# Feed-forward layer norm moved from one tile ahead to two tiles ahead, with the transposes, h split and the GpSimd and Vector prologues rescheduled

A Trainium2 kernel in raw Bass, reviewed for correctness before it was run.

## The reference

~~~python
import numpy as np
import jax
import jax.numpy as jnp
def _softmax(x, axis=-1):
    return jax.nn.softmax(x, axis=axis)
def _gelu(x):
    return jax.nn.gelu(x, approximate=True)
def _silu(x):
    return jax.nn.silu(x)
def _sigmoid(x):
    return jax.nn.sigmoid(x)
def _layernorm(x, axis=-1, eps=1e-05):
    m = jnp.mean(x, axis=axis, keepdims=True)
    v = jnp.var(x, axis=axis, keepdims=True)
    return (x - m) / jnp.sqrt(v + eps)
def _scatter_add(tgt, idx, src, axis=0):
    return tgt.at[idx].add(src)
def _segment_sum(src, seg, n):
    return jax.ops.segment_sum(src, seg, n)
kernel_name = 'mk_macaron_d1_jaxref_r4_1f1334'
def setup_inputs(seed: int=0):
    np.random.seed(seed)
    _w = jnp.asarray
    def _L0_attn_setup():
        import jax, jax.numpy as jnp
        import numpy as np
        B, T, D, N = (8, 512, 256, 64)
        key = jax.random.key(seed)
        ks = jax.random.split(key, 6)
        sD = 1.0 / np.sqrt(D)
        sN = 1.0 / np.sqrt(N)
        return {'x': jax.random.normal(ks[0], (B, T, D), dtype=jnp.float32), 'Wa': jax.random.normal(ks[1], (D, N), dtype=jnp.float32) * sD, 'ba': jnp.zeros((N,), jnp.float32), 'Wb': jax.random.normal(ks[2], (D, N), dtype=jnp.float32) * sD, 'bb': jnp.zeros((N,), jnp.float32), 'Wc': jax.random.normal(ks[3], (D, N), dtype=jnp.float32) * sD, 'bc': jnp.zeros((N,), jnp.float32), 'Wd': jax.random.normal(ks[4], (D, D), dtype=jnp.float32) * sD, 'bd': jnp.zeros((D,), jnp.float32), 'Wy': jax.random.normal(ks[5], (N, D), dtype=jnp.float32) * sN, 'by': jnp.zeros((D,), jnp.float32)}
    _L0_attn_in = _L0_attn_setup()
    def _L0_ffn_setup():
        import jax, jax.numpy as jnp
        import numpy as np
        B, S, H, F, G = (8, 512, 256, 1024, 128)
        EPS = 1e-05
        def _dequant(q, scales, g):
            K, N = q.shape
            w = (q.astype(jnp.float32) - 128.0).reshape(K // g, g, N) * scales[:, None, :]
            return w.reshape(K, N)
        key = jax.random.key(seed)
        ks = jax.random.split(key, 8)
        x = jax.random.normal(ks[0], (B, S, H), dtype=jnp.float32)
        ln_gamma = jnp.ones((H,), jnp.float32)
        ln_beta = jnp.zeros((H,), jnp.float32)
        fc1_q = jax.random.randint(ks[1], (H, F), 0, 64, dtype=jnp.int32)
        fc2_q = jax.random.randint(ks[2], (F, H), 0, 64, dtype=jnp.int32)
        fc1_scales = jax.random.uniform(ks[3], (H // G, F), jnp.float32) * 0.02 + 0.001
        fc2_scales = jax.random.uniform(ks[4], (F // G, H), jnp.float32) * 0.02 + 0.001
        fc1_bias = jax.random.normal(ks[5], (F,), jnp.float32) * 0.02
        fc2_bias = jax.random.normal(ks[6], (H,), jnp.float32) * 0.02
        return {'x': x, 'ln_gamma': ln_gamma, 'ln_beta': ln_beta, 'fc1_q': fc1_q, 'fc1_scales': fc1_scales, 'fc1_bias': fc1_bias, 'fc2_q': fc2_q, 'fc2_scales': fc2_scales, 'fc2_bias': fc2_bias}
    _L0_ffn_in = _L0_ffn_setup()
    _d = {'L0_attn_x': _L0_attn_in['x'], 'L0_attn_Wa': _L0_attn_in['Wa'], 'L0_attn_ba': _L0_attn_in['ba'], 'L0_attn_Wb': _L0_attn_in['Wb'], 'L0_attn_bb': _L0_attn_in['bb'], 'L0_attn_Wc': _L0_attn_in['Wc'], 'L0_attn_bc': _L0_attn_in['bc'], 'L0_attn_Wd': _L0_attn_in['Wd'], 'L0_attn_bd': _L0_attn_in['bd'], 'L0_attn_Wy': _L0_attn_in['Wy'], 'L0_attn_by': _L0_attn_in['by'], 'L0_ffn_ln_gamma': _L0_ffn_in['ln_gamma'], 'L0_ffn_ln_beta': _L0_ffn_in['ln_beta'], 'L0_ffn_fc1_q': _L0_ffn_in['fc1_q'], 'L0_ffn_fc1_scales': _L0_ffn_in['fc1_scales'], 'L0_ffn_fc1_bias': _L0_ffn_in['fc1_bias'], 'L0_ffn_fc2_q': _L0_ffn_in['fc2_q'], 'L0_ffn_fc2_scales': _L0_ffn_in['fc2_scales'], 'L0_ffn_fc2_bias': _L0_ffn_in['fc2_bias']}
    _x0 = _d['L0_attn_x']
    _d['L0_attn_x'] = jax.random.normal(jax.random.fold_in(jax.random.key(seed), 1), (8, 1024, 256), dtype=_x0.dtype)
    del _x0
    return _d
def reference(L0_attn_x, L0_attn_Wa, L0_attn_ba, L0_attn_Wb, L0_attn_bb, L0_attn_Wc, L0_attn_bc, L0_attn_Wd, L0_attn_bd, L0_attn_Wy, L0_attn_by, L0_ffn_ln_gamma, L0_ffn_ln_beta, L0_ffn_fc1_q, L0_ffn_fc1_scales, L0_ffn_fc1_bias, L0_ffn_fc2_q, L0_ffn_fc2_scales, L0_ffn_fc2_bias):
    def _L0_attn_ref(x, Wa, ba, Wb, bb, Wc, bc, Wd, bd, Wy, by):
        import jax, jax.numpy as jnp
        import numpy as np
        B, T, D, N = (8, 512, 256, 64)
        a = jax.nn.sigmoid(jnp.einsum('btd,dn->btn', x, Wa) + ba)
        b = jnp.einsum('btd,dn->btn', x, Wb) + bb
        c = jnp.tanh(jnp.einsum('btd,dn->btn', x, Wc) + bc)
        d = jnp.einsum('btd,de->bte', x, Wd) + bd
        def step(s, abc):
            at, bt, ct = abc
            s = at * s + (1.0 - at) * bt
            return (s, ct * s)
        aT = jnp.swapaxes(a, 0, 1)
        bT = jnp.swapaxes(b, 0, 1)
        cT = jnp.swapaxes(c, 0, 1)
        s0 = jnp.zeros((x.shape[0], Wa.shape[1]), x.dtype)
        _, csT = jax.lax.scan(step, s0, (aT, bT, cT))
        cs = jnp.swapaxes(csT, 0, 1)
        y = jnp.einsum('btn,nd->btd', cs, Wy) + by + d
        return y
    def _L0_ffn_ref(x, ln_gamma, ln_beta, fc1_q, fc1_scales, fc1_bias, fc2_q, fc2_scales, fc2_bias):
        import jax, jax.numpy as jnp
        import numpy as np
        B, S, H, F, G = (8, 512, 256, 1024, 128)
        EPS = 1e-05
        def _dequant(q, scales, g):
            K, N = q.shape
            w = (q.astype(jnp.float32) - 128.0).reshape(K // g, g, N) * scales[:, None, :]
            return w.reshape(K, N)
        residual = x
        mu = jnp.mean(x, axis=-1, keepdims=True)
        var = jnp.mean(jnp.square(x - mu), axis=-1, keepdims=True)
        h = (x - mu) * jax.lax.rsqrt(var + EPS) * ln_gamma + ln_beta
        hf = h.reshape(-1, H)
        w1 = _dequant(fc1_q, fc1_scales, G)
        y = hf @ w1 + fc1_bias
        y = jax.nn.silu(y)
        w2 = _dequant(fc2_q, fc2_scales, G)
        z = y @ w2 + fc2_bias
        return residual + 0.5 * z.reshape(residual.shape)
    x = L0_attn_x
    x = x + 0.5 * _L0_ffn_ref(_layernorm(x, axis=-1), L0_ffn_ln_gamma, L0_ffn_ln_beta, L0_ffn_fc1_q, L0_ffn_fc1_scales, L0_ffn_fc1_bias, L0_ffn_fc2_q, L0_ffn_fc2_scales, L0_ffn_fc2_bias)
    x = x + _L0_attn_ref(_layernorm(x, axis=-1), L0_attn_Wa, L0_attn_ba, L0_attn_Wb, L0_attn_bb, L0_attn_Wc, L0_attn_bc, L0_attn_Wd, L0_attn_bd, L0_attn_Wy, L0_attn_by)
    x = x + 0.5 * _L0_ffn_ref(_layernorm(x, axis=-1), L0_ffn_ln_gamma, L0_ffn_ln_beta, L0_ffn_fc1_q, L0_ffn_fc1_scales, L0_ffn_fc1_bias, L0_ffn_fc2_q, L0_ffn_fc2_scales, L0_ffn_fc2_bias)
    return x
_drawn_inputs = setup_inputs
def setup_inputs(seed=0):
    import zlib
    import numpy as np
    out = dict(_drawn_inputs(seed))
    spreads = {'L0_attn_ba': (0.0, 2.0),
     'L0_attn_bb': (0.0, 2.0),
     'L0_attn_bc': (0.0, 2.0),
     'L0_attn_bd': (0.0, 2.0),
     'L0_attn_by': (0.0, 2.0),
     'L0_ffn_ln_gamma': (1.0, 0.2),
     'L0_ffn_ln_beta': (0.0, 0.1)}
    factors = {'L0_attn_Wa': 8.0,
     'L0_attn_Wb': 8.0,
     'L0_attn_Wc': 8.0,
     'L0_attn_Wd': 61.685,
     'L0_attn_Wy': 8.0,
     'L0_ffn_fc1_bias': 60.275,
     'L0_ffn_fc2_bias': 200.0}
    for name, (base, spread) in spreads.items():
        noise = np.random.default_rng([zlib.crc32(name.encode()), seed]).standard_normal(out[name].shape)
        drawn = base * np.exp(spread * noise) if base else spread * noise
        out[name] = jnp.asarray(drawn.astype(out[name].dtype))
    for name, factor in factors.items():
        out[name] = (out[name] * factor).astype(out[name].dtype)
    return out
~~~

## The kernel before

This version passed the check below.

~~~python
from contextlib import ExitStack
import concourse.bass as bass
from concourse import mybir
ALU = mybir.AluOpType
ACT = mybir.ActivationFunctionType
AX = mybir.AxisListType
F32 = mybir.dt.float32
F32R = mybir.dt.float32r
I32 = mybir.dt.int32
P = 128
TILE = 512
SUB = TILE // P
LAG = 3
WHOLE = 4
WIDE = 4096.0
EPS = 1e-5
ZERO_POINT = 128.0
def macaron_kernel(nc, x, wa, ba, wb, bb, wc, bc, wd, bd, wy, by, gamma, beta,
                   q1, s1, b1, q2, s2, b2, out):
    B, S, D = x.shape
    N = wa.shape[1]
    F = q1.shape[1]
    NT = B * S // TILE
    KC = D // P
    FC = F // P
    PAIRS = (NT - 4) // 2
    SUMS = FC - WHOLE + 1
    assert KC == 2 and 2 * N == P and S == 2 * TILE and FC == 8 and NT % 2 == 0
    assert s1.shape[0] == KC and s2.shape[0] == FC
    x_view = x.rearrange("b s d -> (b s) d").rearrange("(t a p) d -> p t a d", p=P, a=SUB)
    out_view = out.rearrange("b s d -> (b s) d").rearrange("(t a p) d -> p t a d", p=P, a=SUB)
    R_S1, R_B1 = 0, KC * FC
    R_S2 = R_B1 + FC
    R_B2 = R_S2 + FC * KC
    R_GAMMA = R_B2 + KC
    R_BETA = R_GAMMA + KC
    R_AB = R_BETA + KC
    R_C = R_AB + 1
    ROWS = R_C + 1
    with ExitStack() as ctx:
        def sb(name, shape, dt=F32):
            return ctx.enter_context(nc.sbuf_tensor(name, shape, dt))
        def sem(name):
            return ctx.enter_context(nc.semaphore(name))
        resid = sb("resid", [P, NT, SUB, D])
        q1_int = sb("q1_int", [P, KC, F], I32)
        q2_int = sb("q2_int", [P, FC, D], I32)
        q1_sb = sb("q1_sb", [P, KC, F], F32R)
        q1_low = sb("q1_low", [P, KC, F], F32R)
        q2_sb = sb("q2_sb", [P, FC - WHOLE, D], F32R)
        q2_low = sb("q2_low", [P, FC - WHOLE, D], F32R)
        w2_hi = sb("w2_hi", [P, WHOLE, D], F32R)
        w2_lo = sb("w2_lo", [P, WHOLE, D], F32R)
        largest = sb("largest", [P, 4])
        wide_flag = sb("wide_flag", [1, 1], I32)
        wab_sb = sb("wab_sb", [P, KC, 2 * N])
        wc_sb = sb("wc_sb", [P, KC, N])
        wd_sb = sb("wd_sb", [P, KC, D])
        wy_sb = sb("wy_sb", [N + 1, D])
        bias_rows = sb("bias_rows", [N + 1, 2, D])
        rows = sb("rows", [ROWS, P])
        cols = sb("cols", [P, ROWS])
        ident = sb("ident", [P, P])
        minus_half = sb("minus_half", [P, 2 * SUB])
        stats = sb("stats", [P, SUB, 6])
        mean_var = sb("mean_var", [P, SUB, 2])
        var_terms = sb("var_terms", [P, 2 * SUB])
        rstd = sb("rstd", [P, 2 * SUB])
        res_scale = sb("res_scale", [P, SUB])
        res_shift = sb("res_shift", [P, SUB])
        wait_holder = sb("wait_holder", [P, 1])
        xhat = sb("xhat", [P, SUB, D])
        h_full = sb("h_full", [P, KC, TILE])
        h_hi = sb("h_hi", [P, 2, KC, TILE], F32R)
        h_lo = sb("h_lo", [P, 2, KC, TILE], F32R)
        u_sb = sb("u_sb", [P, 2, TILE])
        y_sb = sb("y_sb", [P, 2, TILE])
        g_full = sb("g_full", [P, 2, TILE])
        g_hi = sb("g_hi", [P, 4, TILE], F32R)
        g_lo = sb("g_lo", [P, 4, TILE], F32R)
        z_acc = sb("z_acc", [P, 2, KC, TILE])
        assert WHOLE * D == KC * TILE
        s2_wide = z_acc[:, 0, :, :].rearrange("p k (g d) -> p (k g) d", d=D)
        w2_full = z_acc[:, 1, :, :].rearrange("p k (g d) -> p (k g) d", d=D)
        assert FC * D == 2 * KC * TILE
        xn = q2_int[:, :, :].bitcast(F32).rearrange("p g d -> p (g d)")\
            .rearrange("p (b k n) -> p b k n", b=2, k=KC)
        a_sb = sb("a_sb", [N, 2, TILE])
        b_sb = sb("b_sb", [N, 2, TILE])
        c_sb = sb("c_sb", [N, 2, TILE])
        drive = sb("drive", [N, 2, TILE])
        state = sb("state", [N, 2, TILE])
        cs_sb = sb("cs_sb", [N + 1, 2, TILE])
        ps_fc1 = ctx.enter_context(nc.psum_tensor("ps_fc1", [P, 2, KC, TILE], F32))
        ps_z = ctx.enter_context(nc.psum_tensor("ps_z", [P, KC, TILE], F32))
        ps_tr = ctx.enter_context(nc.psum_tensor("ps_tr", [P, TILE], F32))
        ps_back = ctx.enter_context(nc.psum_tensor("ps_back", [P, TILE], F32))
        ps_ab = ps_z[:, 0, :]
        ps_c = ps_z[0:N, 1, :]
        ps_mix = ps_fc1
        x_loaded = [sem("x_loaded_even"), sem("x_loaded_odd")]
        rows_zero = sem("rows_zero")
        rows_loaded = sem("rows_loaded")
        q1_loaded = sem("q1_loaded")
        q2_loaded = sem("q2_loaded")
        mixer_loaded = sem("mixer_loaded")
        ident_zero = sem("ident_zero")
        consts_ready = sem("consts_ready")
        rows_turned = sem("rows_turned")
        cols_ready = sem("cols_ready")
        q1_ready = sem("q1_ready")
        q2_ready = sem("q2_ready")
        s2_loaded = sem("s2_loaded")
        w2_int_ready = sem("w2_int_ready")
        w2_full_ready = sem("w2_full_ready")
        w2_hi_ready = sem("w2_hi_ready")
        w2_ready = sem("w2_ready")
        largest_found = sem("largest_found")
        largest_turned = sem("largest_turned")
        flag_ready = sem("flag_ready")
        wide_full = sem("wide_full")
        wide_ready = sem("wide_ready")
        mixer_ready = sem("mixer_ready")
        stored = sem("stored")
        stats_done = sem("stats_done")
        aggr_done = sem("aggr_done")
        var_ready = sem("var_ready")
        rstd_ready = sem("rstd_ready")
        res_terms = sem("res_terms")
        xhat_ready = sem("xhat_ready")
        resid_scaled = sem("resid_scaled")
        turned = sem("turned")
        turned_out = sem("turned_out")
        h_ready = sem("h_ready")
        fc1_done = sem("fc1_done")
        u_ready = sem("u_ready")
        y_ready = sem("y_ready")
        g_hi_ready = sem("g_hi_ready")
        g_ready = sem("g_ready")
        fc2_done = sem("fc2_done")
        z_added = sem("z_added")
        back_done = sem("back_done")
        ffn_added = sem("ffn_added")
        ab_done = sem("ab_done")
        c_done = sem("c_done")
        a_ready = sem("a_ready")
        b_ready = sem("b_ready")
        c_ready = sem("c_ready")
        drive_ready = sem("drive_ready")
        state_ready = sem("state_ready")
        cs_ready = sem("cs_ready")
        mix_done = sem("mix_done")
        mix_added = sem("mix_added")
        def col(r):
            return cols[:, r:r + 1]
        def wait(eng, signal, count):
            if type(count) is not int or count > 0:
                eng.wait_ge(signal, count)
        def over_tiles(eng, tile):
            tile(0, 0, False, True)
            tile(1, 1, True, True)
            with eng.Fori(0, PAIRS) as i:
                tile(2 * i + 2, 0, True, True)
                tile(2 * i + 3, 1, True, True)
            tile(NT - 2, 0, True, True)
            tile(NT - 1, 1, True, False)
        block = ctx.enter_context(nc.Block())
        @block.sync
        def _(sp):
            sp.wait_ge(rows_zero, 1)
            small = [(s1.rearrange("k (c p) -> (k c) p", p=P), R_S1, KC * FC),
                     (b1.rearrange("(c p) -> c p", p=P), R_B1, FC),
                     (s2.rearrange("g (n p) -> (g n) p", p=P), R_S2, FC * KC),
                     (b2.rearrange("(n p) -> n p", p=P), R_B2, KC),
                     (gamma.rearrange("(k p) -> k p", p=P), R_GAMMA, KC),
                     (beta.rearrange("(k p) -> k p", p=P), R_BETA, KC)]
            sp.dma_start(resid[:, 0, :, :], x_view[:, 0, :, :]).then_inc(x_loaded[0], 16)
            for src, r, n in small:
                sp.dma_start(rows[r:r + n, :], src).then_inc(rows_loaded, 16)
            for v, r, at in ((ba, R_AB, 0), (bb, R_AB, N), (bc, R_C, 0)):
                sp.dma_start(rows[r:r + 1, at:at + N], v.rearrange("(a n) -> a n", a=1)).then_inc(rows_loaded, 16)
            sp.dma_start(s2_wide, s2[0:WHOLE, :].rearrange("(o g) d -> o g d", o=1).broadcast_to([P, WHOLE, D]))\
              .then_inc(s2_loaded, 16)
            sp.dma_start(resid[:, 1, :, :], x_view[:, 1, :, :]).then_inc(x_loaded[1], 16)
            with sp.Fori(0, NT // 2 - 1) as i:
                for par in range(2):
                    sp.wait_ge(x_loaded[par], 16 * i + 16)
                    sp.dma_start(resid[:, 2 * i + (2 + par), :, :],
                                 x_view[:, 2 * i + (2 + par), :, :]).then_inc(x_loaded[par], 16)
            with sp.Fori(0, NT) as t:
                sp.wait_ge(ffn_added, 2 * t + (2 * NT + 2))
                sp.dma_start(out_view[:, t, :, :], resid[:, t, :, :]).then_inc(stored, 16)
            sp.wait_ge(stored, 16 * NT)
        @block.gpsimd
        def _(pool):
            nc.gpsimd.memset(rows[:, :], 0.0).then_inc(rows_zero, 1)
            nc.gpsimd.memset(ident[:, :], 0.0).then_inc(ident_zero, 1)
            pool.wait_ge(ident_zero, 1)
            nc.gpsimd.affine_select(out=ident[:, :], in_=ident[:, :], compare_op=ALU.not_equal, fill=1.0,
                                    base=0, pattern=[[-1, P]], channel_multiplier=1).then_inc(consts_ready, 1)
            pool.wait_ge(consts_ready, 1)
            nc.gpsimd.memset(cs_sb[N:N + 1, :, :], 1.0).then_inc(consts_ready, 1)
            pool.wait_ge(consts_ready, 2)
            nc.gpsimd.memset(minus_half[:, :], -0.5).then_inc(consts_ready, 1)
            pool.wait_ge(consts_ready, 3)
            def rsqrt(ln, n):
                pool.wait_ge(var_ready, ln + 1)
                nc.gpsimd.tensor_tensor(rstd[:, 0:n], var_terms[:, 0:n], minus_half[:, 0:n],
                                        ALU.pow).then_inc(rstd_ready, 1)
            def h_low(ln, ff, par, c):
                pool.wait_ge(turned_out, 2 * ln + (c + 1))
                wait(pool, fc1_done, FC * ff - FC)
                nc.gpsimd.tensor_tensor(h_lo[:, par, c, :], h_full[:, c, :], h_hi[:, par, c, :].bitcast(F32),
                                        ALU.subtract).then_inc(h_ready, 1)
            def g_low(step, slot):
                pool.wait_ge(g_hi_ready, step + 1)
                wait(pool, fc2_done, 2 * step - 6)
                nc.gpsimd.tensor_tensor(g_lo[:, slot % 4, :], g_full[:, slot % 2, :],
                                        g_hi[:, slot % 4, :].bitcast(F32), ALU.subtract).then_inc(g_ready, 1)
            def feed_forward(ff0, ln0):
                def tile(t, par, before, behind):
                    ff, ln = t + ff0, t + ln0
                    for f in range(FC):
                        if before or f >= 1:
                            g_low(FC * ff + (f - 1), f + 7)
                        if behind:
                            if f == 3:
                                rsqrt(ln + 1, 2 * SUB)
                            if f in (6, 7):
                                h_low(ln + 1, ff + 1, 1 - par, f - 6)
                rsqrt(ln0, 2 * SUB)
                if ff0 == 0:
                    pool.wait_ge(s2_loaded, 16)
                    pool.wait_ge(w2_int_ready, 1)
                    nc.gpsimd.tensor_tensor(w2_full, w2_full, s2_wide, ALU.mult).then_inc(w2_full_ready, 1)
                for c in range(KC):
                    h_low(ln0, ff0, 0, c)
                if ff0 == 0:
                    pool.wait_ge(w2_hi_ready, 1)
                    nc.gpsimd.tensor_tensor(w2_lo[:, :, :], w2_full, w2_hi[:, :, :].bitcast(F32),
                                            ALU.subtract).then_inc(w2_ready, 1)
                over_tiles(pool, tile)
                g_low(FC * (ff0 + NT) - 1, 7)
            feed_forward(0, 0)
            def mixer_tile(t, par, before, behind):
                if behind:
                    rsqrt(t + (NT + 1), SUB)
            rsqrt(NT, SUB)
            over_tiles(pool, mixer_tile)
            feed_forward(NT, 2 * NT)
        @block.scalar
        def _(act):
            act.dma_start(q1_int[:, :, :], q1.rearrange("(k p) f -> p k f", p=P)).then_inc(q1_loaded, 16)
            act.dma_start(q2_int[:, :, :], q2.rearrange("(g p) d -> p g d", p=P)).then_inc(q2_loaded, 16)
            for dst, src in ((wab_sb[:, :, 0:N], wa), (wab_sb[:, :, N:2 * N], wb), (wc_sb[:, :, :], wc),
                             (wd_sb[:, :, :], wd)):
                act.dma_start(dst, src.rearrange("(k p) n -> p k n", p=P)).then_inc(mixer_loaded, 16)
            act.dma_start(wy_sb[0:N, :], wy).then_inc(mixer_loaded, 16)
            for i, v in enumerate((by, bd)):
                act.dma_start(bias_rows[N:N + 1, i, :], v.rearrange("(a n) -> a n", a=1)).then_inc(mixer_loaded, 16)
            act.wait_ge(q1_loaded, 16)
            nc.scalar.activation(q1_sb[:, :, :], q1_int[:, :, :], ACT.Copy, bias=-ZERO_POINT).then_inc(q1_ready, 1)
            act.wait_ge(q2_loaded, 16)
            nc.scalar.activation(q2_sb[:, :, :], q2_int[:, WHOLE:FC, :], ACT.Copy,
                                 bias=-ZERO_POINT).then_inc(q2_ready, 1)
            nc.scalar.activation(w2_full, q2_int[:, 0:WHOLE, :], ACT.Copy,
                                 bias=-ZERO_POINT).then_inc(w2_int_ready, 1)
            act.wait_ge(rows_turned, 1)
            nc.scalar.activation(cols[:, :], ps_back[:, 0:ROWS], ACT.Copy).then_inc(cols_ready, 1)
            act.wait_ge(cols_ready, 1)
            def affine(ln, ff, par, c):
                act.wait_ge(turned, 2 * ln + (c + 1))
                wait(act, h_ready, 2 * ff + (c - 1))
                nc.scalar.activation(h_full[:, c, :], ps_tr[:, :], ACT.Identity, bias=col(R_BETA + c),
                                     scale=col(R_GAMMA + c))
                wait(act, fc1_done, FC * ff - FC)
                nc.scalar.activation(h_hi[:, par, c, :], ps_tr[:, :], ACT.Identity, bias=col(R_BETA + c),
                                     scale=col(R_GAMMA + c)).then_inc(turned_out, 1)
            def first_group(step, f):
                act.wait_ge(fc1_done, step + 1)
                wait(act, y_ready, step - 1)
                nc.scalar.activation(u_sb[:, f % 2, :], ps_fc1[:, f % 2, 0, :], ACT.Identity,
                                     bias=col(R_B1 + f), scale=col(R_S1 + f)).then_inc(u_ready, 1)
            def silu(step, slot):
                act.wait_ge(y_ready, step + 1)
                wait(act, g_ready, step - 1)
                nc.scalar.activation(g_full[:, slot % 2, :], y_sb[:, slot % 2, :], ACT.Silu)
                wait(act, fc2_done, 2 * step - 6)
                nc.scalar.activation(g_hi[:, slot % 4, :], y_sb[:, slot % 2, :],
                                     ACT.Silu).then_inc(g_hi_ready, 1)
            def feed_forward(ff0, ln0):
                def tile(t, par, before, behind):
                    ff, ln = t + ff0, t + ln0
                    for f in range(FC):
                        first_group(FC * ff + f, f)
                        if before or f >= 1:
                            silu(FC * ff + (f - 1), f + 7)
                        if behind and f in (5, 6):
                            affine(ln + 1, ff + 1, 1 - par, f - 5)
                for c in range(KC):
                    affine(ln0, ff0, 0, c)
                over_tiles(act, tile)
                silu(FC * (ff0 + NT) - 1, 7)
            feed_forward(0, 0)
            def turn_out(t, par, c):
                act.wait_ge(turned, 2 * t + (2 * NT + c + 1))
                wait(act, mix_done, 2 * t - 2)
                nc.scalar.activation(xn[:, par, c, :], ps_tr[:, :], ACT.Copy).then_inc(turned_out, 1)
            def mixer_tile(t, par, before, behind):
                act.wait_ge(ab_done, t + 1)
                wait(act, cs_ready, t)
                nc.scalar.activation(a_sb[:, par, :], ps_ab[0:N, :], ACT.Sigmoid,
                                     bias=cols[0:N, R_AB:R_AB + 1]).then_inc(a_ready, 1)
                nc.scalar.activation(b_sb[:, par, :], ps_ab[N:2 * N, :], ACT.Identity,
                                     bias=cols[N:2 * N, R_AB:R_AB + 1]).then_inc(b_ready, 1)
                act.wait_ge(c_done, t + 1)
                nc.scalar.activation(c_sb[:, par, :], ps_c, ACT.Tanh,
                                     bias=cols[0:N, R_C:R_C + 1]).then_inc(c_ready, 1)
                if behind:
                    for c in range(KC):
                        turn_out(t + 1, 1 - par, c)
            for c in range(KC):
                turn_out(0, 0, c)
            over_tiles(act, mixer_tile)
            feed_forward(NT, 2 * NT)
        @block.vector
        def _(dve):
            def variance(ln, t, twice):
                for a in range(SUB):
                    last = nc.vector.bn_stats(stats[:, a, :], resid[:, t, a, :])
                last.then_inc(stats_done, 1)
                dve.wait_ge(stats_done, ln + 1)
                nc.vector.memset(wait_holder[:, :], 0.0)
                for a in range(SUB):
                    last = nc.vector.bn_aggr(mean_var[:, a, :], stats[:, a, :])
                last.then_inc(aggr_done, 1)
                dve.wait_ge(aggr_done, ln + 1)
                last = nc.vector.tensor_scalar(var_terms[:, 0:SUB], mean_var[:, :, 1], EPS, None, ALU.add)
                if twice:
                    last = nc.vector.tensor_scalar(var_terms[:, SUB:2 * SUB], mean_var[:, :, 1], 1.0 + EPS,
                                                   EPS * EPS, ALU.mult, ALU.add)
                last.then_inc(var_ready, 1)
            def normalise(ln, t, twice):
                dve.wait_ge(rstd_ready, ln + 1)
                wait(dve, turned, 2 * ln)
                at = SUB if twice else 0
                for a in range(SUB):
                    last = nc.vector.tensor_scalar(xhat[:, a, :], resid[:, t, a, :], mean_var[:, a, 0:1],
                                                   rstd[:, at + a:at + a + 1], ALU.subtract, ALU.mult)
                last.then_inc(xhat_ready, 1)
            def residual(ln, ff, t):
                nc.vector.tensor_scalar(res_scale[:, :], rstd[:, 0:SUB], 0.5, 1.0, ALU.mult, ALU.add)
                nc.vector.scalar_tensor_tensor(out=res_shift[:, :], in0=mean_var[:, :, 0], scalar=-0.5,
                                               in1=rstd[:, 0:SUB], op0=ALU.mult, op1=ALU.mult).then_inc(res_terms, 1)
                dve.wait_ge(res_terms, ff + 1)
                for a in range(SUB):
                    last = nc.vector.tensor_scalar(resid[:, t, a, :], resid[:, t, a, :], res_scale[:, a:a + 1],
                                                   res_shift[:, a:a + 1], ALU.mult, ALU.add)
                last.then_inc(resid_scaled, 1)
            def second_group(step, f):
                dve.wait_ge(u_ready, step + 1)
                wait(dve, g_hi_ready, step - 1)
                nc.vector.scalar_tensor_tensor(out=y_sb[:, f % 2, :], in0=ps_fc1[:, f % 2, 1, :],
                                               scalar=col(R_S1 + FC + f), in1=u_sb[:, f % 2, :],
                                               op0=ALU.mult, op1=ALU.add).then_inc(y_ready, 1)
            def add_group(step, ff, g, par):
                if g < WHOLE - 1:
                    return
                for n in range(KC):
                    dve.wait_ge(fc2_done, 2 * step + (n + 1))
                    r = R_S2 + KC * g + n
                    if g == WHOLE - 1:
                        wait(dve, back_done, 2 * ff - 2)
                        op = nc.vector.tensor_scalar(z_acc[:, par, n, :], ps_z[:, n, :], col(R_B2 + n), None,
                                                     ALU.add)
                    else:
                        dve.wait_ge(z_added, 2 * SUMS * ff + (2 * (g - WHOLE) + n + 1))
                        op = nc.vector.scalar_tensor_tensor(out=z_acc[:, par, n, :], in0=ps_z[:, n, :],
                                                            scalar=col(r), in1=z_acc[:, par, n, :],
                                                            op0=ALU.mult, op1=ALU.add)
                    op.then_inc(z_added, 1)
            def add_ffn(ff, t, half):
                dve.wait_ge(back_done, 2 * ff + (half + 1))
                dve.wait_ge(resid_scaled, ff + 1)
                part = resid[:, t, 2 * half:2 * half + 2, :]
                nc.vector.scalar_tensor_tensor(out=part, in0=ps_back[:, :].rearrange("p (a d) -> p a d", a=2),
                                               scalar=0.25, in1=part, op0=ALU.mult,
                                               op1=ALU.add).then_inc(ffn_added, 1)
            def feed_forward(ff0, ln0):
                def tile(t, par, before, behind):
                    ff, ln = t + ff0, t + ln0
                    for f in range(FC):
                        second_group(FC * ff + f, f)
                        if before or f >= LAG:
                            g = (f - LAG) % FC
                            if f >= LAG:
                                add_group(FC * ff + (f - LAG), ff, g, par)
                            else:
                                add_group(FC * ff + (f - LAG), ff - 1, g, 1 - par)
                        if behind:
                            if f == 3:
                                if ff0 == 0:
                                    loaded_wait(t, par)
                                variance(ln + 1, t + 1, True)
                            if f == 4:
                                normalise(ln + 1, t + 1, True)
                            if f == 5:
                                residual(ln + 1, ff + 1, t + 1)
                        if before and f in (4, 6):
                            add_ffn(ff - 1, t - 1, (f - 4) // 2)
                def loaded_wait(t, par):
                    dve.wait_ge(x_loaded[1 - par], 8 * t + (16 if par == 0 else 24))
                if ff0 == 0:
                    dve.wait_ge(x_loaded[0], 16)
                variance(ln0, 0, True)
                normalise(ln0, 0, True)
                residual(ln0, ff0, 0)
                if ff0 == 0:
                    prepare_weights()
                over_tiles(dve, tile)
                end = ff0 + NT
                for f in range(LAG):
                    add_group(FC * end + f - LAG, end - 1, FC + f - LAG, 1)
                for half in range(2):
                    add_ffn(end - 1, NT - 1, half)
            def prepare_weights():
                dve.wait_ge(q1_ready, 1)
                nc.vector.tensor_reduce(out=largest[:, 0:1], in_=q1_sb[:, :, :].bitcast(F32), axis=AX.XY,
                                        op=ALU.max, apply_absolute_value=True)
                dve.wait_ge(q2_ready, 1)
                nc.vector.tensor_reduce(out=largest[:, 1:2], in_=q2_sb[:, :, :].bitcast(F32), axis=AX.XY,
                                        op=ALU.max, apply_absolute_value=True).then_inc(largest_found, 1)
                dve.wait_ge(largest_found, 1)
                nc.vector.tensor_reduce(out=largest[:, 2:3], in_=largest[:, 0:2], axis=AX.X,
                                        op=ALU.max).then_inc(largest_found, 1)
                dve.wait_ge(largest_turned, 1)
                nc.vector.tensor_reduce(out=largest[0:1, 3:4], in_=ps_z[0:1, 0, 0:P], axis=AX.X,
                                        op=ALU.max).then_inc(largest_found, 1)
                dve.wait_ge(largest_found, 3)
                nc.vector.tensor_scalar(wide_flag[:, :], largest[0:1, 3:4], WIDE, None,
                                        ALU.is_ge).then_inc(flag_ready, 1)
                dve.wait_ge(w2_full_ready, 1)
                nc.vector.tensor_copy(w2_hi[:, :, :], w2_full).then_inc(w2_hi_ready, 1)
                dve.wait_ge(mixer_loaded, 16 * 7)
                nc.vector.tensor_tensor(wy_sb[N:N + 1, :], bias_rows[N:N + 1, 0, :], bias_rows[N:N + 1, 1, :],
                                        ALU.add).then_inc(mixer_ready, 1)
                dve.wait_ge(cols_ready, 1)
                dve.wait_ge(flag_ready, 1)
                wide = dve.value_load(wide_flag[0:1, 0:1], min_val=0, max_val=1)
                with dve.If(wide > 0):
                    for low, high, whole in ((q1_low[:, :, :], q1_sb[:, :, :], q1_int[:, :, :]),
                                             (q2_low[:, :, :], q2_sb[:, :, :], q2_int[:, WHOLE:FC, :])):
                        nc.vector.tensor_scalar(whole.bitcast(F32), whole, -ZERO_POINT, None,
                                                ALU.add).then_inc(wide_full, 1)
                        dve.wait_ge(wide_full, 1 if low.shape[1] == KC else 2)
                        nc.vector.tensor_tensor(low, whole.bitcast(F32), high.bitcast(F32),
                                                ALU.subtract).then_inc(wide_ready, 1)
            feed_forward(0, 0)
            def scan(t, par):
                dve.wait_ge(b_ready, t + 1)
                nc.vector.scalar_tensor_tensor(out=drive[:, par, :], in0=a_sb[:, par, :], scalar=1.0,
                                               in1=b_sb[:, par, :], op0=ALU.subtract,
                                               op1=ALU.mult).then_inc(drive_ready, 1)
                dve.wait_ge(drive_ready, t + 1)
                nc.vector.tensor_tensor_scan(state[:, par, :], a_sb[:, par, :], drive[:, par, :],
                                             state[:, 0, TILE - 1:TILE] if par else 0.0,
                                             ALU.mult, ALU.subtract).then_inc(state_ready, 1)
                dve.wait_ge(state_ready, t + 1)
                dve.wait_ge(c_ready, t + 1)
                wait(dve, mix_done, 2 * t - 2)
                nc.vector.tensor_tensor(cs_sb[0:N, par, :], c_sb[:, par, :], state[:, par, :],
                                        ALU.mult).then_inc(cs_ready, 1)
            def add_mixer(t, par, half):
                dve.wait_ge(mix_done, 2 * t + (half + 1))
                part = resid[:, t, 2 * half:2 * half + 2, :]
                nc.vector.tensor_tensor(part, ps_mix[:, par, half, :].rearrange("p (a d) -> p a d", a=2), part,
                                        ALU.add).then_inc(mix_added, 1)
            def mixer_tile(t, par, before, behind):
                if behind:
                    variance(t + (NT + 1), t + 1, False)
                    normalise(t + (NT + 1), t + 1, False)
                scan(t, par)
                for half in range(2):
                    add_mixer(t, par, half)
            variance(NT, 0, False)
            normalise(NT, 0, False)
            over_tiles(dve, mixer_tile)
            dve.wait_ge(mix_added, 2 * NT)
            feed_forward(NT, 2 * NT)
        @block.tensor
        def _(pe):
            pe.wait_ge(consts_ready, 3)
            pe.wait_ge(rows_loaded, 16 * 9)
            nc.tensor.transpose(ps_back[:, 0:ROWS], rows[:, :], ident[0:ROWS, 0:ROWS]).then_inc(rows_turned, 1)
            def turn(ln, c):
                pe.wait_ge(xhat_ready, ln + 1)
                wait(pe, turned_out, 2 * ln + c)
                for a in range(SUB):
                    last = nc.tensor.transpose(ps_tr[:, a * P:(a + 1) * P], xhat[:, a, c * P:(c + 1) * P],
                                               ident[:, :])
                last.then_inc(turned, 1)
            def products(out, pairs, start=True, stop=True):
                for i, (w, v) in enumerate(pairs):
                    last = nc.tensor.matmul(out, w, v, start=start and i == 0, stop=stop and i == len(pairs) - 1)
                return last
            def fc1(step, ff, f, par):
                if f == 0:
                    pe.wait_ge(h_ready, 2 * ff + 2)
                wait(pe, y_ready, step - 1)
                for k in range(KC):
                    last = products(ps_fc1[:, f % 2, k, :],
                                    [(w[:, k, f * P:(f + 1) * P], h[:, par, k, :])
                                     for w in q1_parts for h in (h_hi, h_lo)])
                last.then_inc(fc1_done, 1)
            def fc2(step, ff, g):
                pe.wait_ge(g_ready, step + 1)
                for n in range(KC):
                    if g == 0:
                        wait(pe, z_added, 2 * SUMS * ff + (n - 1))
                    if g >= WHOLE:
                        pe.wait_ge(z_added, 2 * SUMS * ff + (2 * (g - WHOLE) + n + 1))
                    if g < WHOLE:
                        weights = [w[:, g, n * P:(n + 1) * P] for w in (w2_hi, w2_lo)]
                    else:
                        weights = [w[:, g - WHOLE, n * P:(n + 1) * P] for w in q2_parts]
                    products(ps_z[:, n, :], [(w, v[:, g % 4, :]) for w in weights for v in (g_hi, g_lo)],
                             start=g == 0 or g >= WHOLE, stop=g >= WHOLE - 1).then_inc(fc2_done, 1)
            def turn_back(ff, par, half):
                pe.wait_ge(z_added, 2 * SUMS * ff + 2 * SUMS)
                wait(pe, ffn_added, 2 * ff + half)
                for a in range(2):
                    at = (2 * half + a) * P
                    for n in range(KC):
                        last = nc.tensor.transpose(ps_back[:, a * D + n * P:a * D + (n + 1) * P],
                                                   z_acc[:, par, n, at:at + P], ident[:, :])
                last.then_inc(back_done, 1)
            def feed_forward(ff0, ln0):
                def tile(t, par, before, behind):
                    ff, ln = t + ff0, t + ln0
                    for f in range(FC):
                        fc1(FC * ff + f, ff, f, par)
                        if before or f >= LAG:
                            fc2(FC * ff + (f - LAG), ff if f >= LAG else ff - 1, (f - LAG) % FC)
                        if behind and f in (5, 6):
                            turn(ln + 1, f - 5)
                        if before and f in (3, 5):
                            turn_back(ff - 1, 1 - par, (f - 3) // 2)
                if ff0:
                    for c in range(KC):
                        turn(ln0, c)
                over_tiles(pe, tile)
                end = ff0 + NT
                for f in range(LAG):
                    fc2(FC * end + f - LAG, end - 1, FC + f - LAG)
                for half in range(2):
                    turn_back(end - 1, 1, half)
            def mixer_tile(t, par, before, behind):
                pe.wait_ge(turned_out, 2 * t + (2 * NT + 2))
                wait(pe, b_ready, t)
                for k in range(KC):
                    last = nc.tensor.matmul(ps_ab, wab_sb[:, k, :], xn[:, par, k, :],
                                            start=k == 0, stop=k == KC - 1)
                last.then_inc(ab_done, 1)
                wait(pe, c_ready, t)
                for k in range(KC):
                    last = nc.tensor.matmul(ps_c, wc_sb[:, k, :], xn[:, par, k, :],
                                            start=k == 0, stop=k == KC - 1)
                last.then_inc(c_done, 1)
                wait(pe, mix_added, 2 * t - 2)
                for a in range(SUB):
                    for k in range(KC):
                        nc.tensor.matmul(ps_mix[:, par, a // 2, (a % 2) * D:(a % 2 + 1) * D],
                                         xn[:, par, k, a * P:(a + 1) * P], wd_sb[:, k, :],
                                         start=a % 2 == 0 and k == 0, stop=False, skip_group_check=True)
                if behind:
                    for c in range(KC):
                        turn(t + (NT + 1), c)
                pe.wait_ge(cs_ready, t + 1)
                for a in range(SUB):
                    mm = nc.tensor.matmul(ps_mix[:, par, a // 2, (a % 2) * D:(a % 2 + 1) * D],
                                          cs_sb[:, par, a * P:(a + 1) * P], wy_sb[:, :],
                                          start=False, stop=a % 2 == 1, skip_group_check=True)
                    if a % 2:
                        mm.then_inc(mix_done, 1)
            def program():
                feed_forward(0, 0)
                pe.wait_ge(mixer_ready, 1)
                for c in range(KC):
                    turn(NT, c)
                pe.wait_ge(ffn_added, 2 * NT)
                over_tiles(pe, mixer_tile)
                pe.wait_ge(mix_added, 2 * NT)
                feed_forward(NT, 2 * NT)
            for c in range(KC):
                turn(0, c)
            pe.wait_ge(largest_found, 2)
            nc.tensor.transpose(ps_z[0:1, 0, 0:P], largest[:, 2:3], ident[:, :]).then_inc(largest_turned, 1)
            pe.wait_ge(cols_ready, 1)
            pe.wait_ge(w2_ready, 1)
            pe.wait_ge(flag_ready, 1)
            wide = pe.value_load(wide_flag[0:1, 0:1], min_val=0, max_val=1)
            with pe.If(wide > 0):
                q1_parts, q2_parts = (q1_sb, q1_low), (q2_sb, q2_low)
                pe.wait_ge(wide_ready, 2)
                program()
            with pe.Else():
                q1_parts, q2_parts = (q1_sb,), (q2_sb,)
                program()
_INS = ['L0_attn_x', 'L0_attn_Wa', 'L0_attn_ba', 'L0_attn_Wb', 'L0_attn_bb', 'L0_attn_Wc', 'L0_attn_bc',
        'L0_attn_Wd', 'L0_attn_bd', 'L0_attn_Wy', 'L0_attn_by', 'L0_ffn_ln_gamma', 'L0_ffn_ln_beta',
        'L0_ffn_fc1_q', 'L0_ffn_fc1_scales', 'L0_ffn_fc1_bias', 'L0_ffn_fc2_q', 'L0_ffn_fc2_scales',
        'L0_ffn_fc2_bias']
def kernel(**inputs):
    import numpy as _np
    import concourse.bacc as _bacc
    from concourse import mybir as _mybir
    from concourse.bass_utils import run_bass_kernel_spmd as _run
    nc = _bacc.Bacc("TRN2", target_bir_lowering=False, num_devices=1)
    arrays, args = {}, []
    for name in _INS:
        a = _np.ascontiguousarray(inputs[name])
        arrays[f"in_{name}"] = a
        args.append(nc.dram_tensor(f"in_{name}", a.shape, _mybir.dt.from_np(a.dtype), kind="ExternalInput").ap())
    shape = inputs['L0_attn_x'].shape
    out = nc.dram_tensor("out_x", shape, _mybir.dt.float32, kind="ExternalOutput").ap()
    macaron_kernel(nc, *args, out)
    r = _run(nc, [arrays], core_ids=[0])
    return r.results[0]["out_x"]
~~~

## The change

The change takes the layer-norm work off the critical path of each feed-forward tile. The Vector engine now computes variance, normalisation and residual scaling for tile t+2 while tile t runs. The normalised tile t+1 therefore already waits in `xhat`, and its transposes, affine copies and low parts can be issued early in the tile (f = 0..5) instead of at f = 5..7. `over_tiles` passes counts of tiles before and behind instead of booleans, and the prologue of each feed-forward half prepares two tiles.

~~~diff
--- before.py
+++ after.py
@@ -156,15 +156,15 @@
         def wait(eng, signal, count):
             if type(count) is not int or count > 0:
                 eng.wait_ge(signal, count)
         def over_tiles(eng, tile):
-            tile(0, 0, False, True)
-            tile(1, 1, True, True)
+            tile(0, 0, 0, 2)
+            tile(1, 1, 1, 2)
             with eng.Fori(0, PAIRS) as i:
-                tile(2 * i + 2, 0, True, True)
-                tile(2 * i + 3, 1, True, True)
-            tile(NT - 2, 0, True, True)
-            tile(NT - 1, 1, True, False)
+                tile(2 * i + 2, 0, 2, 2)
+                tile(2 * i + 3, 1, 2, 2)
+            tile(NT - 2, 0, 2, 1)
+            tile(NT - 1, 1, 2, 0)
         block = ctx.enter_context(nc.Block())
         @block.sync
         def _(sp):
             sp.wait_ge(rows_zero, 1)
@@ -222,14 +222,14 @@
                     ff, ln = t + ff0, t + ln0
                     for f in range(FC):
                         if before or f >= 1:
                             g_low(FC * ff + (f - 1), f + 7)
-                        if behind:
-                            if f == 3:
-                                rsqrt(ln + 1, 2 * SUB)
-                            if f in (6, 7):
-                                h_low(ln + 1, ff + 1, 1 - par, f - 6)
+                        if behind >= 1 and f in (2, 5):
+                            h_low(ln + 1, ff + 1, 1 - par, f // 5)
+                        if behind >= 2 and f == 3:
+                            rsqrt(ln + 2, 2 * SUB)
                 rsqrt(ln0, 2 * SUB)
+                rsqrt(ln0 + 1, 2 * SUB)
                 if ff0 == 0:
                     pool.wait_ge(s2_loaded, 16)
                     pool.wait_ge(w2_int_ready, 1)
                     nc.gpsimd.tensor_tensor(w2_full, w2_full, s2_wide, ALU.mult).then_inc(w2_full_ready, 1)
@@ -294,10 +294,10 @@
                     for f in range(FC):
                         first_group(FC * ff + f, f)
                         if before or f >= 1:
                             silu(FC * ff + (f - 1), f + 7)
-                        if behind and f in (5, 6):
-                            affine(ln + 1, ff + 1, 1 - par, f - 5)
+                        if behind and f in (1, 4):
+                            affine(ln + 1, ff + 1, 1 - par, f // 4)
                 for c in range(KC):
                     affine(ln0, ff0, 0, c)
                 over_tiles(act, tile)
                 silu(FC * (ff0 + NT) - 1, 7)
@@ -396,28 +396,30 @@
                             if f >= LAG:
                                 add_group(FC * ff + (f - LAG), ff, g, par)
                             else:
                                 add_group(FC * ff + (f - LAG), ff - 1, g, 1 - par)
-                        if behind:
+                        if behind >= 2:
                             if f == 3:
                                 if ff0 == 0:
-                                    loaded_wait(t, par)
-                                variance(ln + 1, t + 1, True)
+                                    dve.wait_ge(x_loaded[par], 8 * t + (32 if par == 0 else 24))
+                                variance(ln + 2, t + 2, True)
                             if f == 4:
-                                normalise(ln + 1, t + 1, True)
+                                normalise(ln + 2, t + 2, True)
                             if f == 5:
-                                residual(ln + 1, ff + 1, t + 1)
+                                residual(ln + 2, ff + 2, t + 2)
                         if before and f in (4, 6):
                             add_ffn(ff - 1, t - 1, (f - 4) // 2)
-                def loaded_wait(t, par):
-                    dve.wait_ge(x_loaded[1 - par], 8 * t + (16 if par == 0 else 24))
                 if ff0 == 0:
                     dve.wait_ge(x_loaded[0], 16)
                 variance(ln0, 0, True)
                 normalise(ln0, 0, True)
                 residual(ln0, ff0, 0)
                 if ff0 == 0:
                     prepare_weights()
+                    dve.wait_ge(x_loaded[1], 16)
+                variance(ln0 + 1, 1, True)
+                normalise(ln0 + 1, 1, True)
+                residual(ln0 + 1, ff0 + 1, 1)
                 over_tiles(dve, tile)
                 end = ff0 + NT
                 for f in range(LAG):
                     add_group(FC * end + f - LAG, end - 1, FC + f - LAG, 1)
@@ -540,10 +542,10 @@
                     for f in range(FC):
                         fc1(FC * ff + f, ff, f, par)
                         if before or f >= LAG:
                             fc2(FC * ff + (f - LAG), ff if f >= LAG else ff - 1, (f - LAG) % FC)
-                        if behind and f in (5, 6):
-                            turn(ln + 1, f - 5)
+                        if behind and f in (0, 3):
+                            turn(ln + 1, f // 3)
                         if before and f in (3, 5):
                             turn_back(ff - 1, 1 - par, (f - 3) // 2)
                 if ff0:
                     for c in range(KC):
~~~

## The check

The check is the build for the chip, then a run in the instruction-level simulator with its race detector on. The run must end, and the outputs must be finite and agree with the reference within bounds. The ways it can end:

A. it passes
B. a data race: two accesses to the same memory (SBUF, PSUM or DRAM) that nothing orders, a PSUM bank conflict among them
C. a semaphore race: a wait that different increments can meet, or an increment or clear that is not ordered with a wait and can change what the wait sees
D. deadlock or hang: instructions wait on each other for ever, whether the build finds the cycle, the simulator stops, or the run times out
E. NaN or inf turns up in an output or on the way
F. wrong values: finite, but they differ from the reference by more than the check allows
G. a read of memory that was never written or still holds another tile's data, or an access out of bounds
H. the build refuses the kernel: no space, an operand or instruction that the hardware rules do not allow, or a check of the builder such as low-precision accumulation
I. the chip stops the program with an error

## The review, before the run

**Prologue of the first feed-forward (least trusted).** Both GpSimd and Vector gained a second layer norm here, at different places relative to the weight preparation.

GpSimd now runs `rsqrt(ln0, 2 * SUB)`, then `rsqrt(ln0 + 1, 2 * SUB)`, and only then the `if ff0 == 0:` block that multiplies `w2_full` by `s2_wide` and increments `w2_full_ready`. With ln0 = 0 the second rsqrt does `pool.wait_ge(var_ready, 2)`.

`var_ready` rises by one per `variance` call: one `last.then_inc(var_ready, 1)`, even with `twice`. Vector's order is `variance(0)`, `normalise(0)`, `residual(0)`, `prepare_weights()`, `dve.wait_ge(x_loaded[1], 16)`, `variance(1)`. So `var_ready` is 1 until `prepare_weights()` returns.

Inside `prepare_weights()` stands `dve.wait_ge(w2_full_ready, 1)`. Its only increment is the GpSimd multiply behind the wait for `var_ready` ≥ 2.
- GpSimd waits for Vector's `variance(1)`.
- Vector waits for GpSimd's `w2_full` multiply.

No other instruction increments either semaphore, and each engine follows program order. The cycle is closed and does not depend on timing or data.

The other engines then stop too. Tensor passes `turn(0, 0)`, `turn(0, 1)` and the `largest` transpose, then stands at `pe.wait_ge(w2_ready, 1)`. Scalar finishes both `affine` calls and waits for `fc1_done` in `first_group`. Sync can load all of x, then waits for `ffn_added`.

In the old version GpSimd had one rsqrt before the weight block, and `variance(1)` came at f = 3 of tile 0, so no cycle existed.

**Earlier waits in the prologue.** `largest_turned` needs Tensor past `turn(0, 1)`. That needs `turned_out` ≥ 1 from Scalar's `affine`, which needs `cols_ready`. All of these proceed, so Vector does reach the `w2_full_ready` wait.

**Second feed-forward prologue.** It has no weight block. Vector's `variance(ln0 + 1)` follows `residual(ln0)` directly, and `normalise(ln0 + 1)` waits for `turned` ≥ 2·ln0 + 2, which Tensor's two turns supply. Safe.

**Tile counts.** NT = 16 and PAIRS = 6, so the loop covers t = 2..13. `behind >= 2` holds for t = 0..13 and prepares tiles 2..15; the prologue prepares 0 and 1. `behind` is truthy for t = 0..14, so turns, affines and `h_low` cover 1..15. The mixer's `if behind:` keeps its old meaning.

**Input waits.** Even t waits for 8t + 32 on `x_loaded[0]`: t = 0 gives 32, the second even load, tile 2. Odd t waits for 8t + 24: t = 1 gives 32, tile 3. Correct.

**xhat, one buffer.** `normalise(ln + 2)` at f = 4 waits for `turned` ≥ 2·ln + 4, reached by `turn(ln + 1, 1)` at f = 3. That turn needs `affine` c = 0 at f = 1. No cycle in steady state.

**ps_tr, h_full, h_hi, h_lo.** `turn` waits for `turned_out` ≥ 2·ln + c. `affine` waits for the previous `h_low` of the same c through `h_ready`. Writes of `h_hi` and `h_lo` into the other parity wait for `fc1_done` ≥ FC·ff, the end of the previous tile. These hold at the earlier positions.

**rstd, mean_var, res_scale.** `variance(ln + 2)` follows `residual(ln + 1)` on Vector, and GpSimd rewrites `rstd` only after `var_ready`. Safe.

**Numerics and layout.** Formulas, dtypes, PSUM groups and shapes are unchanged, so no new value, bounds or build fault appears. The instructions that run before the stall are almost all those of the passing version.

Chances: A 2%, B 1%, C 1%, D 94%, E 0.5%, F 0.5%, G 0.5%, H 0.5%, I 0%.

Forecast: D.

## The result

The version deadlocked.

~~~text
DeadlockException: Deadlock detected!
simulate(): machine quiescent with 13 timeline(s) still parked — deadlock:
  core 0 I-146: parked on SemWait { wait: SyncWait { sync_type: semaphore, id: 127, ant_name: Some("var_ready"), wait_mode: sem_ge_imm, wait_value: Some(2), wait_reg: None }, receive_overhead_ns: 35 }
  core 0 I-148: parked on DeviceAcquire { device: Engine { engine: Pool, component: WAIT_STAGE }, role: OTHER, parts: DeviceParts { mask: 65535, mode: 0 } }
  core 0 I-2155: parked on SemWait { wait: SyncWait { sync_type: semaphore, id: 115, ant_name: Some("w2_full_ready"), wait_mode: sem_ge_imm, wait_value: Some(1), wait_reg: None }, receive_overhead_ns: 7 }
  core 0 I-2157: parked on DeviceAcquire { device: Engine { engine: DVE, component: WAIT_STAGE }, role: OTHER, parts: DeviceParts { mask: 65535, mode: 0 } }
  core 0 I-2159: parked on DeviceAcquire { device: Engine { engine: DVE, component: WAIT_STAGE }, role: OTHER, parts: DeviceParts { mask: 65535, mode: 0 } }
  core 0 I-4022: parked on SemWait { wait: SyncWait { sync_type: semaphore, id: 117, ant_name: Some("w2_ready"), wait_mode: sem_ge_imm, wait_value: Some(1), wait_reg: None }, receive_overhead_ns: 12 }
  core 0 I-853: parked on SemWait { wait: SyncWait { sync_type: semaphore, id: 135, ant_name: Some("fc1_done"), wait_mode: sem_ge_imm, wait_value: Some(1), wait_reg: None }, receive_overhead_ns: 8 }
  core 0 I-855: parked on DeviceAcquire { device: Engine { engine: Activation, component: WAIT_STAGE }, role: OTHER, parts: DeviceParts { mask: 65535, mode: 0 } }
  core 0 I-857: parked on DeviceAcquire { device: Engine { engine: Activation, component: WAIT_STAGE }, role: OTHER, parts: DeviceParts { mask: 65535, mode: 0 } }
  core 0 I-858: parked on DeviceAcquire { device: Engine { engine: Activation, component: WAIT_STAGE }, role: OTHER, parts: DeviceParts { mask: 65535, mode: 0 } }
  core 0 I-860: parked on DeviceAcquire { device: Engine { engine: Activation, component: WAIT_STAGE }, role: OTHER, parts: DeviceParts { mask: 65535, mode: 0 } }
  core 0 I-8711: parked on SemWait { wait: SyncWait { sync_type: semaphore, id: 143, ant_name: Some("ffn_added"), wait_mode: sem_ge_reg, wait_value: None, wait_reg: Some("SP_tmp_113") }, receive_overhead_ns: 0 }
  core 0 I-8916: parked on DeviceAcquire { device: Engine { engine: Activation, component: WAIT_STAGE }, role: OTHER, parts: DeviceParts { mask: 65535, mode: 0 } }
  Core 0: PL waits for DVE, DVE waits for PL.
  The program has branches, so an instruction said to be still to come may never run.
[cut]
~~~

## The repair

A later version passed the same check. Against the failing version:

~~~diff
--- before.py
+++ after.py
@@ -228,7 +228,6 @@
                         if behind >= 2 and f == 3:
                             rsqrt(ln + 2, 2 * SUB)
                 rsqrt(ln0, 2 * SUB)
-                rsqrt(ln0 + 1, 2 * SUB)
                 if ff0 == 0:
                     pool.wait_ge(s2_loaded, 16)
                     pool.wait_ge(w2_int_ready, 1)
@@ -239,6 +238,7 @@
                     pool.wait_ge(w2_hi_ready, 1)
                     nc.gpsimd.tensor_tensor(w2_lo[:, :, :], w2_full, w2_hi[:, :, :].bitcast(F32),
                                             ALU.subtract).then_inc(w2_ready, 1)
+                rsqrt(ln0 + 1, 2 * SUB)
                 over_tiles(pool, tile)
                 g_low(FC * (ff0 + NT) - 1, 7)
             feed_forward(0, 0)
~~~

## Which parts matter

Each of these was run through the same check:

- only the part of the repair at lines 231 to 231 (from `rsqrt(ln0 + 1, 2 * SUB)`) of the failing version: deadlocked, as before
- only the part of the repair at lines 242 to 242 (from `over_tiles(pool, tile)`) of the failing version: deadlocked, as before

## Why

**The fault.** Two engines were each given a second layer norm in the prologue of `feed_forward(0, 0)`, on opposite sides of an existing handshake.

GpSimd, in code order:
1. `rsqrt(ln0, 2 * SUB)` waits for `var_ready` ≥ 1.
2. The added `rsqrt(ln0 + 1, 2 * SUB)` runs `pool.wait_ge(var_ready, ln + 1)`, which is ≥ 2.
3. Only then comes the `if ff0 == 0:` block with the multiply `w2_full, w2_full, s2_wide`, the sole source of `w2_full_ready`.

Vector, in code order:
1. `variance(ln0, 0, True)` raises `var_ready` to 1. `normalise` and `residual` follow.
2. `prepare_weights()` contains `dve.wait_ge(w2_full_ready, 1)`.
3. Only after it returns does `variance(ln0 + 1, 1, True)` raise `var_ready` to 2.

GpSimd's step 2 stands before its step 3 and needs Vector's step 3. Vector's step 2 stands before its step 3 and needs GpSimd's step 3. The cycle is closed. The tool shows both ends: `var_ready` with `wait_value: Some(2)`, `w2_full_ready` with `wait_value: Some(1)`, and "PL waits for DVE, DVE waits for PL."

The other semaphore waits in the list are consequences.
- Tensor stands at `pe.wait_ge(w2_ready, 1)`. The increment is the `w2_lo` subtract, later on GpSimd.
- Scalar waits for `fc1_done` ≥ 1, which Tensor would give after that wait.
- Sync waits for `ffn_added`.

The `DeviceAcquire` entries name the WAIT_STAGE of Pool, DVE and Activation. Each of these engines also has a semaphore wait in the list.

The stall does not depend on the data. Vector's wait for `w2_full_ready` comes before `with dve.If(wide > 0):`, and Tensor's wait for `w2_ready` before its own branch.

**The repair.** It moves `rsqrt(ln0 + 1, 2 * SUB)` from before the weight block to after the `w2_lo` subtract, just before `over_tiles(pool, tile)`. GpSimd now makes `w2_full`, runs the two `h_low` calls, and makes `w2_lo` before it asks for `var_ready` ≥ 2. Vector gets `w2_full_ready`, leaves `prepare_weights()` and reaches `variance(ln0 + 1, 1, True)`. This removes the cycle itself; no check is silenced.

Both halves of the move are needed, as the part runs show.
- Only the added line: the early call is still there, so the original cycle stands. This version deadlocked.
- Only the removal: this deadlocked too, by a different path as the code reads. Vector's prologue `normalise(ln0 + 1, 1, True)` waits for `rstd_ready` ≥ 2, but GpSimd has incremented it once. GpSimd is in `over_tiles`, where its first `g_low` needs `g_hi_ready` ≥ 1. That comes from Scalar's `silu` on step 0, which needs Vector's `second_group`, after the prologue. Tensor meanwhile stops at `turn(ln + 1, 0)` for `xhat_ready` ≥ 2, which the same `normalise` would give.

The tool text of the two part runs is not printed, so this second path rests on the code alone.

**Not involved.** The new `over_tiles` counts, the load waits, and the moved `turn`, `affine` and `h_low` calls are unchanged in the passing version. The second call of `feed_forward` has no weight block. The early position would not have closed this cycle there, but the failing run never got that far.

## On a chip

A chip would hang too: the code leaves each of the two engines at a wait whose remaining increments all lie behind the other's wait, and the Trainium skill's page on debugging hangs lists an unsatisfiable set of semaphore waits as a cause of kernel hangs. This rests on the code and that page; no run on a chip is shown.

## The review in hindsight

The review was right. The deciding step was to write out both prologues in program order and count `var_ready`: "So `var_ready` is 1 until `prepare_weights()` returns." With `dve.wait_ge(w2_full_ready, 1)` inside that function and the multiply behind GpSimd's second rsqrt, the cycle followed. The tool names the same two semaphores, with the values 2 and 1.

It also placed the other engines correctly: Tensor at `w2_ready`, Scalar at `fc1_done`, Sync at `ffn_added`. The parts it cleared (tile counts, load waits, the reuse of `xhat` and `ps_tr`) stand unchanged in the version that passed.

One sentence is loose: "No other instruction increments either semaphore". Every `variance` call increments `var_ready`. The point that matters is that all calls after the first come later on Vector, behind its wait.

## What to carry to other kernels

When a change adds a stage to the prologue of several engines, write each engine's prologue in program order and place the new wait and the new increment relative to every handshake already there. A wait put before an increment on one engine, while its partner has the matching increment behind its wait for that one, is a deadlock whatever the data, if nothing else supplies either increment and no branch skips these instructions. A repair by moving such a call needs both the removal and the insertion: here either one alone still deadlocked. Check a branch that runs only the first time (`if ff0 == 0:`) as a separate program.
